# A change to a kernel

A Trainium2 kernel in Tile for eight cores. Each change is traced through the code before it is run; then its result is given, and at the end why.

## The inputs

From the reference program:

~~~python
kernel_name = 'mk_seq_postln_d1_jaxref_r4_6d01df'
~~~

The reference program's inputs, by name, type and shape, before any split over the cores:

~~~text
L0_attn_x: bfloat16 [16, 512, 256]
L0_attn_Wq: bfloat16 [256, 256]
L0_attn_bq: bfloat16 [256]
L0_attn_Wk: bfloat16 [256, 256]
L0_attn_bk: bfloat16 [256]
L0_attn_Wv: bfloat16 [256, 256]
L0_attn_bv: bfloat16 [256]
L0_attn_Wo: bfloat16 [256, 256]
L0_attn_bo: bfloat16 [256]
L0_ffn_wqkv: bfloat16 [2, 256, 1536]
L0_ffn_q_scale: bfloat16 [2, 64]
L0_ffn_k_scale: bfloat16 [2, 64]
L0_ffn_wo: bfloat16 [2, 512, 256]
L0_ffn_ln_g: bfloat16 [2, 256]
L0_ffn_ln_b: bfloat16 [2, 256]
L0_ffn_w1: bfloat16 [2, 256, 1364]
L0_ffn_b1: bfloat16 [2, 1364]
L0_ffn_w2: bfloat16 [2, 682, 256]
L0_ffn_b2: bfloat16 [2, 256]
~~~

## The kernel

This version passes the check below.

~~~python
import math
import numpy as np
import ml_dtypes
import concourse.bass as bass
from concourse import mybir
BF = mybir.dt.bfloat16
F32 = mybir.dt.float32
ACT = mybir.ActivationFunctionType
ALU = mybir.AluOpType
AX = mybir.AxisListType
EXPSET = "natural_log_exp_and_others"
def input_shard_spec():
    return {"L0_attn_x": (("core_a", "core_b", "hbm"), None, None)}
def _rope_tables():
    half = np.arange(0, 64, 2, dtype=np.float32)
    inv = 1.0 / 10000.0 ** (half / 64)
    t = np.arange(512, dtype=np.float32)
    fr = t[None, :] * inv[:, None]
    base = (half + 0.4 * 64) / (1.4 * 64)
    power = (t - 256) / 64.0
    sc = base[:, None] ** power[None, :]
    tabs = [np.cos(fr) * sc, np.sin(fr) * sc, np.cos(fr) / sc, np.sin(fr) / sc]
    full = np.stack([np.tile(a, (4, 1)) for a in tabs], axis=1)
    return np.ascontiguousarray(full.astype(ml_dtypes.bfloat16))
def _mats():
    eye = np.eye(128, dtype=np.float32)
    cen = np.eye(256, dtype=np.float32) - 1.0 / 256
    cen = cen.reshape(2, 128, 256).transpose(1, 0, 2).reshape(128, 512)
    one = np.full((128, 128), 1.0 / 256, np.float32)
    blk = np.kron(np.eye(4, dtype=np.float32), np.ones((32, 32), np.float32))
    neg = np.where(np.arange(128)[None, :] < np.arange(128)[:, None], -1e4, 0.0).astype(np.float32)
    return np.ascontiguousarray(np.concatenate([eye, cen, one, blk, neg], axis=1).astype(ml_dtypes.bfloat16))
def kernel(tc, ins, outs):
    nc = tc.nc
    out = outs[0]
    NS = mybir.DependencyInfo(mybir.DependencyClass.NoSync, mybir.DependencyReason.DATA)
    MT = [(m * 128, min(128, 682 - m * 128)) for m in range(6)]
    def after(inst, prevs):
        for p in prevs:
            tc.add_manual_dep(inst.ins, p.ins.name, NS, reason="order")
        return inst
    with tc.sbuf_pool(name="const", bufs=1) as cp, tc.psum_pool(name="ps", bufs=1) as ps, \
            tc.sbuf_pool(name="rot", bufs=2) as rp:
        def sc_tile(shape=(128, 2, 512), dt=F32):
            return ps.tile(list(shape), dt, tag="sc", bufs=2, name="sc")
        def mm_tile(shape=(128, 512), dt=F32):
            return ps.tile(list(shape), dt, tag="mm", bufs=4, name="mm")
        def b10(name):
            return rp.tile([128, 2, 512], BF, name=name, tag="b10", bufs=5)
        def f5(name):
            return rp.tile([128, 512], F32, name=name, tag="f5", bufs=3)
        def b5(name):
            return rp.tile([128, 512], BF, name=name, tag="b5", bufs=4)
        def big(shape, name):
            return rp.tile(shape, BF, name=name, tag="E", bufs=6)
        def ot_tile(shape, name):
            return rp.tile(shape, BF, name=name, tag="ot", bufs=4)
        xn = cp.tile([128, 8, 256], BF, name="xn")
        xsrc = ins["L0_attn_x"][:, :, :].rearrange("b (k p) e -> p (b k) e", p=128)
        mats = cp.tile([128, 1024], BF, name="mats")
        msrc = nc.inline_tensor(_mats(), name="matsc")
        wnat = ot_tile([128, 4, 2, 256], "wnat")
        pA = cp.tile([16, 128], BF, name="pA")
        pB = cp.tile([48, 128], BF, name="pB")
        bvr = cp.tile([1, 256], BF, name="bvr")
        nc.vector.memset(pA[:], 0.0)
        nc.vector.memset(pB[:], 0.0)
        def wsrc4(nm):
            return ins["L0_attn_" + nm][:, :].rearrange("(t p) e -> p t e", p=128)
        nc.sync.dma_start(out=xn[:, 0:2], in_=xsrc[:, 0:2])
        nc.scalar.dma_start(out=mats[:, 0:128], in_=msrc[:, 0:128])
        nc.scalar.dma_start(out=xn[:, 2:4], in_=xsrc[:, 2:4])
        nc.sync.dma_start(out=wnat[:, 0], in_=wsrc4("Wq"))
        nc.scalar.dma_start(out=wnat[:, 1], in_=wsrc4("Wk"))
        for j, nm in enumerate(["bq", "bk"]):
            [nc.sync, nc.scalar][j].dma_start(
                out=pA[4 * j:4 * j + 4].rearrange("g (i r) -> g i r", r=32)[:, :, 0:16],
                in_=ins["L0_attn_" + nm][:].rearrange("(g i d) -> g i d", g=4, i=4))
        nc.sync.dma_start(out=wnat[:, 2], in_=wsrc4("Wv"))
        nc.scalar.dma_start(out=pA[8:10], in_=ins["L0_attn_bo"][:].rearrange("(t p) -> t p", p=128))
        nc.sync.dma_start(out=bvr[:], in_=ins["L0_attn_bv"][:].rearrange("(o n) -> o n", o=1))
        nc.scalar.dma_start(out=wnat[:, 3], in_=wsrc4("Wo"))
        nc.sync.dma_start(out=xn[:, 4:8], in_=xsrc[:, 4:8])
        nc.scalar.dma_start(out=mats[:, 128:1024], in_=msrc[:, 128:1024])
        for j, nm in enumerate(["q_scale", "k_scale"]):
            nc.sync.dma_start(
                out=pB[4 * j:4 * j + 4].rearrange("q (i r) -> q i r", r=32),
                in_=ins["L0_ffn_" + nm][:, :].flatten().rearrange("(q r) -> q r", r=32).unsqueeze(1)
                .to_broadcast([4, 4, 32]))
        for r0, nm in ((8, "b2"), (12, "ln_g"), (16, "ln_b")):
            nc.sync.dma_start(out=pB[r0:r0 + 4],
                              in_=ins["L0_ffn_" + nm][:, :].flatten().rearrange("(q p) -> q p", p=128))
        for l in range(2):
            for hf in range(2):
                r0 = 20 + l * 12 + hf * 6
                nc.sync.dma_start(out=pB[r0:r0 + 5],
                                  in_=ins["L0_ffn_b1"][l, hf * 682:hf * 682 + 640].rearrange("(m p) -> m p", p=128))
                nc.sync.dma_start(out=pB[r0 + 5:r0 + 6, 0:42],
                                  in_=ins["L0_ffn_b1"][l, hf * 682 + 640:hf * 682 + 682].rearrange("(o n) -> o n", o=1))
        rope = big([128, 4, 512], "rope")
        nc.sync.dma_start(out=rope[:], in_=nc.inline_tensor(_rope_tables(), name="ropec")[:, :, :])
        wv2 = cp.tile([128, 2, 2, 512], BF, name="wv2")
        wqk = cp.tile([128, 2, 2, 4, 2, 4, 32], BF, name="wqk")
        wo2 = cp.tile([128, 2, 4, 256], BF, name="wo2")
        w1 = cp.tile([128, 2, 2, 1364], BF, name="w1")
        w2 = cp.tile([128, 2, 6, 256], BF, name="w2")
        ident = mats[:, 0:128]
        cen = mats[:, 128:640].rearrange("p (t e) -> p t e", t=2)
        ones = mats[:, 640:768]
        blk = mats[:, 768:896]
        neg = mats[:, 896:1024].unsqueeze(1).to_broadcast([128, 2, 128])
        one_r = cp.tile([1, 128], BF, name="one_r")
        nc.vector.memset(one_r[:], 1.0)
        nc.scalar.preload_act_table_set(EXPSET)
        x0 = cp.tile([128, 2, 2, 512], BF, name="x0")
        def load_xT(b):
            for t in range(2):
                pt = mm_tile(dt=BF)
                for k in range(4):
                    nc.tensor.transpose(pt[:, k * 128:(k + 1) * 128], xn[:, b * 4 + k, t * 128:(t + 1) * 128], ident)
                nc.vector.tensor_copy(x0[:, t, b], pt[:])
        wT = rp.tile([128, 2, 2, 4, 4, 32], BF, name="wT", tag="hid", bufs=2)
        nc.gpsimd.memset(wT[:, 0], 0.0)
        nc.gpsimd.memset(wT[:, 1], 0.0)
        wvT = cp.tile([128, 2, 256], BF, name="wvT")
        woP = b10("woP")
        woPv = woP[:].rearrange("p t (g i d) -> p t g i d", g=4, i=4)
        woT = cp.tile([128, 4, 256], BF, name="woT")
        def w_T(j):
            for et in range(2):
                pt = mm_tile((128, 256), BF)
                for ot in range(2):
                    nc.tensor.transpose(pt[:, ot * 128:(ot + 1) * 128], wnat[:, j, ot, et * 128:(et + 1) * 128], ident)
                if j < 2:
                    nc.vector.tensor_copy(wT[:, j, et, :, :, 0:16], pt[:].rearrange("p (g i d) -> p g i d", g=4, i=4))
                else:
                    nc.vector.tensor_copy(wvT[:, et], pt[:])
        load_xT(0)
        w_T(0)
        w_T(1)
        colA = cp.tile([128, 16], F32, name="colA")
        colAb = cp.tile([128, 16], BF, name="colAb")
        pt = mm_tile((128, 16), BF)
        nc.tensor.transpose(pt[:, 0:16], pA[:], ident[0:16, 0:16])
        nc.vector.tensor_copy(colA[:], pt[:])
        x1 = cp.tile([128, 2, 2, 514], BF, name="x1")
        xa = cp.tile([128, 2, 2, 514], BF, name="xa")
        x2 = cp.tile([128, 2, 2, 514], BF, name="x2")
        def rstd_of(sq, b_eps=1e-5):
            v = mm_tile()
            for t in range(2):
                nc.tensor.matmul(v[:], lhsT=ones, rhs=sq[:, t], start=t == 0, stop=t == 1)
            ve = f5("ve")
            nc.vector.tensor_scalar(ve[:], v[:], b_eps, None, ALU.add)
            lv = f5("lv")
            nc.scalar.activation(lv[:], ve[:], ACT.Ln)
            r = b5("rstd")
            nc.scalar.activation(r[:], lv[:], ACT.Exp, scale=-0.5)
            return r
        def projA(b):
            qk = []
            vv = rp.tile([128, 4, 16, 32], BF, name="vv", tag="v", bufs=3)
            nc.gpsimd.memset(vv[:], 0.0)
            for g in range(4):
                t = rp.tile([128, 2, 512], BF, name="qk", tag="q", bufs=8)
                for j in range(2):
                    p = mm_tile()
                    for et in range(2):
                        nc.tensor.matmul(p[:], lhsT=wT[:, j, et, g].rearrange("p i d -> p (i d)"),
                                         rhs=x0[:, et, b], start=et == 0, stop=et == 1)
                    nc.vector.tensor_scalar(t[:, j], p[:], colA[:, j * 4 + g:j * 4 + g + 1], None, ALU.add)
                qk.append(t)
            if b == 0:
                w_T(2)
            for k in range(4):
                p = mm_tile((128, 256))
                for et in range(2):
                    nc.tensor.matmul(p[:], lhsT=x0[:, et, b, k * 128:(k + 1) * 128], rhs=wvT[:, et],
                                     start=et == 0, stop=False)
                nc.tensor.matmul(p[:], lhsT=one_r[:, 0:128], rhs=bvr[:], start=False, stop=True)
                nc.vector.tensor_copy(vv[:, k, :, 0:16], p[:].rearrange("p (h d) -> p h d", d=16))
            return qk, vv
        def attnA(qk, vv):
            oT = ot_tile([128, 4, 512], "oT")
            for qh in range(2):
                qsl = slice(qh * 256, qh * 256 + 256)
                es = []
                for k in range(4):
                    e = big([128, 2, 2, 2, 2, 256], "E")
                    ef = e[:].rearrange("p a v u g q -> p (a v u g) q")
                    for a in range(2):
                        for v in range(2):
                            s = sc_tile((128, 2, 2, 256))
                            for g2 in range(2):
                                for u in range(2):
                                    i = 2 * v + u
                                    g = 2 * a + g2
                                    pp = slice(32 * i, 32 * i + 32)
                                    nc.tensor.matmul(s[:, u, g2], lhsT=qk[g][pp, 1, k * 128:(k + 1) * 128],
                                                     rhs=qk[g][pp, 0, qsl], start=True, stop=True)
                            nc.scalar.activation(e[:, a, v].rearrange("p u g q -> p (u g q)"),
                                                 s[:].rearrange("p u g q -> p (u g q)"), ACT.Exp, scale=0.25)
                    z = mm_tile((128, 256))
                    for h in range(16):
                        nc.tensor.matmul(z[:], lhsT=ident, rhs=ef[:, h], start=h == 0, stop=h == 15)
                    lz = rp.tile([128, 256], F32, name="lz", tag="lz", bufs=2)
                    nc.scalar.activation(lz[:], z[:], ACT.Ln)
                    r = rp.tile([128, 256], BF, name="rz", tag="rz", bufs=2)
                    nc.scalar.activation(r[:], lz[:], ACT.Exp, scale=-1.0)
                    for hh in range(2):
                        sl = slice(hh * 8, hh * 8 + 8)
                        nc.vector.tensor_tensor(ef[:, sl], ef[:, sl], r[:].unsqueeze(1).to_broadcast([128, 8, 256]),
                                                ALU.mult)
                    es.append(e)
                for gp in range(2):
                    o = mm_tile((128, 2, 256))
                    for g2 in range(2):
                        g = gp * 2 + g2
                        for k in range(4):
                            for i in range(4):
                                nc.tensor.matmul(o[32 * i:32 * i + 32, g2], lhsT=vv[:, k, g * 4 + i],
                                                 rhs=es[k][:, gp, i // 2, i % 2, g2], start=k == 0, stop=k == 3)
                    nc.vector.tensor_copy(oT[:, gp * 2:gp * 2 + 2, qsl], o[:])
            return oT
        def postA(b, oT):
            y = sc_tile()
            for t in range(2):
                ts = slice(t * 128, t * 128 + 128)
                for g in range(4):
                    nc.tensor.matmul(y[:, t], lhsT=woT[:, g, ts], rhs=oT[:, g], start=g == 0, stop=False)
                for ek in range(2):
                    nc.tensor.matmul(y[:, t], lhsT=cen[:, ek, ts], rhs=x0[:, ek, b], start=False, stop=ek == 1)
            xc = b10("xc")
            sq = b10("sq")
            for t in range(2):
                nc.vector.tensor_scalar(xc[:, t], y[:, t], cbo[:, t:t + 1], None, ALU.add)
            nc.scalar.activation(sq[:], xc[:], ACT.Square)
            r = rstd_of(sq)
            nc.vector.tensor_tensor(x1[:, :, b, 2:514], xc[:], r[:].unsqueeze(1).to_broadcast([128, 2, 512]),
                                    ALU.mult)
        pj0 = projA(0)
        load_xT(1)
        for t in (x1, xa, x2):
            nc.gpsimd.memset(t[:, :, :, 0:2], 0.0)
        nc.gpsimd.memset(woP[:], 0.0)
        nc.gpsimd.tensor_copy(woPv[:, :, :, :, 0:16], wnat[:, 3].rearrange("p t (g i d) -> p t g i d", g=4, i=4))
        for l in range(2):
            wsrc = ins["L0_ffn_wqkv"][l].rearrange("(t p) n -> p t n", p=128)
            for et in range(2):
                wst = b10("wst")
                nc.sync.dma_start(out=wst[:].rearrange("p a b -> p (a b)"), in_=wsrc[:, et, 0:1024])
                src = wst[:].rearrange("p a (s i f r) -> p (a s) i f r", s=2, i=4, f=2)
                for hf in range(2):
                    nc.gpsimd.tensor_copy(wqk[:, l, et, :, hf], src[:, :, :, hf])
            nc.sync.dma_start(out=wv2[:, l], in_=wsrc[:, :, 1024:1536])
            nc.sync.dma_start(out=wo2[:, l], in_=ins["L0_ffn_wo"][l].rearrange("(t p) n -> p t n", p=128))
            nc.sync.dma_start(out=w1[:, l], in_=ins["L0_ffn_w1"][l].rearrange("(t p) n -> p t n", p=128))
            nc.sync.dma_start(out=w2[:, l, 0:5], in_=ins["L0_ffn_w2"][l, 0:640].rearrange("(t p) n -> p t n", p=128))
            nc.sync.dma_start(out=w2[0:42, l, 5], in_=ins["L0_ffn_w2"][l, 640:682])
        cbo = cp.tile([128, 2], F32, name="cbo")
        colB = cp.tile([128, 48], F32, name="colB")
        colBb = cp.tile([128, 48], BF, name="colBb")
        crow = cp.tile([1, 256], BF, name="crow")
        tabs = cp.tile([128, 2, 2, 2, 2, 512], BF, name="tabs")
        b1c = cp.tile([128, 2, 12], F32, name="b1c")
        w2m = cp.tile([128, 6], F32, name="w2m")
        def prepA():
            nc.vector.tensor_copy(colAb[:], colA[:])
            p = mm_tile((128, 2))
            for t in range(2):
                for ek in range(2):
                    nc.tensor.matmul(p[:, t:t + 1], lhsT=cen[:, ek, t * 128:t * 128 + 128], rhs=colAb[:, 8 + ek:9 + ek],
                                     start=ek == 0, stop=ek == 1)
            nc.vector.tensor_copy(cbo[:], p[:])
            for g in range(4):
                p = mm_tile((128, 256))
                for t in range(2):
                    nc.tensor.matmul(p[:], lhsT=woPv[:, t, g].rearrange("p i d -> p (i d)"), rhs=cen[:, t],
                                     start=t == 0, stop=t == 1)
                nc.vector.tensor_copy(woT[:, g], p[:])
        def prepB():
            p = mm_tile((128, 48), BF)
            nc.tensor.transpose(p[:, 0:48], pB[:], ident[0:48, 0:48])
            nc.vector.tensor_copy(colB[:], p[:])
            nc.vector.tensor_copy(colBb[:], p[:])
            for l in range(2):
                for j in range(2):
                    for hf in range(2):
                        s_own = colB[:, j * 4 + l * 2 + hf:j * 4 + l * 2 + hf + 1]
                        s_oth = colB[:, j * 4 + l * 2 + 1 - hf:j * 4 + l * 2 + 2 - hf]
                        nc.vector.tensor_scalar(tabs[:, l, j, 0, hf], rope[:, 2 * j], s_own, None, ALU.mult)
                        nc.vector.tensor_scalar(tabs[:, l, j, 1, hf], rope[:, 2 * j + 1], s_oth,
                                                -1.0 if hf == 0 else 1.0, ALU.mult, ALU.mult)
        def prepF(l):
            bp = mm_tile((128, 12))
            for hf in range(2):
                for m, (m0, mn) in enumerate(MT):
                    c0 = hf * 682 + m0
                    for t in range(2):
                        nc.tensor.matmul(bp[0:mn, hf * 6 + m:hf * 6 + m + 1], lhsT=w1[:, l, t, c0:c0 + mn],
                                         rhs=colBb[:, 16 + l * 2 + t:17 + l * 2 + t], start=t == 0, stop=t == 1)
            for hf in range(2):
                a, c = hf * 6, 20 + l * 12 + hf * 6
                nc.vector.tensor_tensor(b1c[:, l, a:a + 5], bp[:, a:a + 5], colB[:, c:c + 5], ALU.add)
                nc.vector.tensor_tensor(b1c[0:42, l, a + 5:a + 6], bp[0:42, a + 5:a + 6], colB[0:42, c + 5:c + 6],
                                        ALU.add)
            for t in range(2):
                nc.vector.tensor_scalar(w1[:, l, t], w1[:, l, t], colB[:, 12 + l * 2 + t:13 + l * 2 + t], None,
                                        ALU.mult)
        def prepL():
            p = mm_tile((128, 256))
            for t in range(2):
                nc.tensor.matmul(p[0:1], lhsT=colBb[:, 10 + t:11 + t], rhs=cen[:, t], start=t == 0, stop=t == 1)
            nc.vector.tensor_copy(crow[:], p[0:1])
            for n, ks in ((128, slice(0, 5)), (42, slice(5, 6))):
                nc.vector.tensor_reduce(out=w2m[0:n, ks], in_=w2[0:n, 1, ks], axis=AX.X, op=ALU.add)
                nc.vector.tensor_scalar(w2m[0:n, ks], w2m[0:n, ks], 1.0 / 256, None, ALU.mult)
            for k in range(6):
                n = MT[k][1]
                nc.vector.tensor_scalar(w2[0:n, 1, k], w2[0:n, 1, k], w2m[0:n, k:k + 1], None, ALU.subtract)
        def hview(xt, ek, b, a=0, n=512):
            s = 2 if ek == 0 else 1
            return xt[:, ek, b, s + a:s + a + n]
        def qkrot(l, xt, b):
            res = {}
            for g in range(2):
                for j in range(2):
                    p = sc_tile()
                    for hf in range(2):
                        for et in range(2):
                            nc.tensor.matmul(p[:, hf], lhsT=wqk[:, l, et, 2 * j + g, hf].rearrange("p i r -> p (i r)"),
                                             rhs=hview(xt, et, b), start=et == 0, stop=et == 1)
                    sq = b10("sqq")
                    nc.scalar.activation(sq[:], p[:], ACT.Square)
                    ss = mm_tile()
                    for hf in range(2):
                        nc.tensor.matmul(ss[:], lhsT=blk, rhs=sq[:, hf], start=hf == 0, stop=hf == 1)
                    lv = f5("lvq")
                    nc.scalar.activation(lv[:], ss[:], ACT.Ln, scale=65536.0)
                    iv = b5("ivq")
                    nc.scalar.activation(iv[:], lv[:], ACT.Exp, scale=-0.5)
                    qn = b10("qn")
                    for hf in range(2):
                        nc.vector.scalar_tensor_tensor(qn[:, hf], iv[:], 1e12 / 256.0, p[:, hf], ALU.min, ALU.mult)
                    pa = b10("pa")
                    pb = b10("pb")
                    nc.vector.tensor_tensor(pa[:], qn[:], tabs[:, l, j, 0], ALU.mult)
                    for hf in range(2):
                        nc.vector.tensor_tensor(pb[:, hf], qn[:, 1 - hf], tabs[:, l, j, 1, hf], ALU.mult)
                    q = rp.tile([128, 2, 512], BF, tag="q", bufs=8, name="q")
                    nc.vector.tensor_tensor(q[:], pa[:], pb[:], ALU.add)
                    res[(g, j)] = q
            return res
        def vproj(l, xt, b):
            vt = rp.tile([128, 4, 8, 65], BF, name="vt", tag="v", bufs=3)
            nc.gpsimd.memset(vt[:, :, :, 64:65], 1.0)
            for k in range(4):
                p = mm_tile()
                for et in range(2):
                    nc.tensor.matmul(p[:], lhsT=hview(xt, et, b, k * 128, 128), rhs=wv2[:, l, et],
                                     start=et == 0, stop=et == 1)
                nc.scalar.activation(vt[:, k, :, 0:64], p[:].rearrange("p (h d) -> p h d", d=64), ACT.Copy)
            return vt
        def attnB(qs, vt):
            ot = ot_tile([128, 4, 512], "ot")
            for g in range(2):
                e = big([128, 4, 4, 256], "eB")
                for kp in range(2):
                    for ip in range(2):
                        s = sc_tile()
                        for i2 in range(2):
                            sv = s[:, i2].rearrange("p (k q) -> p k q", k=2)[:, :, 0:128]
                            nc.tensor.matmul(sv, lhsT=ident, rhs=neg, start=True, stop=False,
                                             skip_group_check=True)
                        for kk in range(2):
                            kb = kp * 2 + kk
                            w = 256 if kb < 3 else 128
                            for hf in range(2):
                                for i2 in range(2):
                                    pp = slice(32 * (ip * 2 + i2), 32 * (ip * 2 + i2) + 32)
                                    nc.tensor.matmul(s[:, i2, kk * 256:kk * 256 + w],
                                                     lhsT=qs[(g, 1)][pp, hf, kb * 128:kb * 128 + 128],
                                                     rhs=qs[(g, 0)][pp, hf, kb * 128:kb * 128 + w],
                                                     start=False, stop=kk == 1 and hf == 1,
                                                     skip_group_check=True)
                        n = 512 if kp == 0 else 384
                        ev = e[:, ip * 2:ip * 2 + 2, kp * 2:kp * 2 + 2].rearrange("p i k q -> p i (k q)")[:, :, 0:n]
                        nc.scalar.activation(ev, s[:, :, 0:n], ACT.Exp, scale=8.0 * 65536.0)
                for i in range(4):
                    nc.gpsimd.affine_select(out=e[:, i, 0:3, 128:256], in_=e[:, i, 0:3, 128:256],
                                            pattern=[[0, 3], [-1, 128]], compare_op=ALU.is_ge, fill=0.0, base=0,
                                            channel_multiplier=1)
                for w in range(4):
                    o = mm_tile((128, 4, 65))
                    for i in range(4):
                        h = g * 4 + i
                        nc.tensor.matmul(o[:, i], lhsT=e[:, i, w, 0:128], rhs=vt[:, w, h],
                                         start=True, stop=w == 0)
                        if w > 0:
                            nc.tensor.matmul(o[:, i], lhsT=e[:, i, w - 1, 128:256], rhs=vt[:, w - 1, h],
                                             start=False, stop=True)
                    r = rp.tile([128, 4], F32, name="rb", tag="rb", bufs=4)
                    nc.vector.reciprocal(r[:], o[:, :, 64])
                    nc.vector.tensor_tensor(
                        ot[:, w, g * 256:(g + 1) * 256].rearrange("p (i d) -> p i d", d=64), o[:, :, 0:64],
                        r[:].unsqueeze(2).to_broadcast([128, 4, 64]), ALU.mult)
            return ot
        def woB(l, b, ot, xt, xo):
            oTb = ot_tile([128, 4, 512], "oTb")
            for c in range(4):
                pt = mm_tile(dt=BF)
                for w in range(4):
                    nc.tensor.transpose(pt[:, w * 128:(w + 1) * 128], ot[:, w, c * 128:(c + 1) * 128], ident)
                nc.vector.tensor_copy(oTb[:, c], pt[:])
            for t in range(2):
                ts = slice(t * 128, t * 128 + 128)
                y = mm_tile()
                for c in range(4):
                    nc.tensor.matmul(y[:], lhsT=wo2[:, l, c, ts], rhs=oTb[:, c], start=c == 0, stop=c == 3)
                nc.vector.tensor_tensor(xo[:, t, b, 2:514], y[:], xt[:, t, b, 2:514], ALU.add)
        def lnB(b, xi):
            hc = sc_tile()
            for t in range(2):
                for ek in range(2):
                    nc.tensor.matmul(hc[:, t], lhsT=cen[:, ek, t * 128:t * 128 + 128], rhs=hview(xi, ek, b),
                                     start=ek == 0, stop=ek == 1)
            sq = b10("sq")
            nc.scalar.activation(sq[:], hc[:], ACT.Square)
            r = rstd_of(sq)
            hn = rp.tile([128, 2, 512], BF, tag="hn", bufs=2, name="hn")
            nc.vector.tensor_tensor(hn[:], hc[:], r[:].unsqueeze(1).to_broadcast([128, 2, 512]), ALU.mult)
            return hn
        def w1mm(l, hn, c0, mn):
            p = mm_tile()
            for t in range(2):
                nc.tensor.matmul(p[0:mn], lhsT=w1[:, l, t, c0:c0 + mn], rhs=hn[:, t], start=t == 0, stop=t == 1)
            return p
        def ffn1(l, b, hn):
            hid = rp.tile([128, 6, 512], BF, tag="hid", bufs=2, name="hid")
            nc.vector.memset(hid[:, 5], 0.0)
            for m, (m0, mn) in enumerate(MT):
                p = w1mm(l, hn, 682 + m0, mn)
                if m % 2:
                    nc.vector.tensor_scalar(hid[0:mn, m], p[0:mn], b1c[0:mn, l, 6 + m:7 + m], None, ALU.add)
                else:
                    nc.scalar.activation(hid[0:mn, m], p[0:mn], ACT.Identity, bias=b1c[0:mn, l, 6 + m:7 + m])
            with tc.high_priority():
                gi = nc.scalar.activation(hid[:], hid[:], ACT.Gelu)
                after(nc.scalar.preload_act_table_set(EXPSET), [gi])
            for m, (m0, mn) in enumerate(MT):
                p = w1mm(l, hn, m0, mn)
                nc.vector.scalar_tensor_tensor(hid[0:mn, m], p[0:mn], b1c[0:mn, l, m:m + 1], hid[0:mn, m],
                                               ALU.add, ALU.mult)
            return hid
        def ffn2(b, hid, xi, xo):
            for t in range(2):
                ts = slice(t * 128, t * 128 + 128)
                y = mm_tile()
                for m, (m0, mn) in enumerate(MT):
                    nc.tensor.matmul(y[:], lhsT=w2[0:mn, 0, m, ts], rhs=hid[0:mn, m], start=m == 0, stop=m == 5)
                nc.vector.scalar_tensor_tensor(xo[:, t, b, 2:514], y[:], colB[:, 8 + t:9 + t], xi[:, t, b, 2:514],
                                               ALU.add, ALU.add)
        def attn(l, b, xt, xo):
            qs = qkrot(l, xt, b)
            vt = vproj(l, xt, b)
            ot = attnB(qs, vt)
            woB(l, b, ot, xt, xo)
        fin = xn
        dst = out[:, :, :].rearrange("(c b) (k p) e -> p c (b k) e", c=8, p=128)
        def last(b, hid):
            for kp in range(2):
                ys = []
                mv = rp.tile([128, 2, 2], F32, name="mv")
                for k2 in range(2):
                    k = kp * 2 + k2
                    y = mm_tile((128, 256))
                    ys.append(y)
                    tsl = slice(k * 128, k * 128 + 128)
                    for m, (m0, mn) in enumerate(MT):
                        nc.tensor.matmul(y[:], lhsT=hid[0:mn, m, tsl], rhs=w2[0:mn, 1, m], start=m == 0, stop=False)
                    for t in range(2):
                        nc.tensor.matmul(y[:], lhsT=xa[:, t, b, 2 + k * 128:130 + k * 128], rhs=cen[:, t],
                                         start=False, stop=False)
                        nc.tensor.matmul(y[:], lhsT=x1[:, t, b, 2 + k * 128:130 + k * 128], rhs=cen[:, t],
                                         start=False, stop=False)
                    nc.tensor.matmul(y[:], lhsT=one_r[:, 0:128], rhs=crow[:], start=False, stop=True)
                    st = rp.tile([128, 6], F32, name="st")
                    nc.vector.bn_stats(out=st[:], in_=y[:])
                    nc.vector.bn_aggr(out=mv[:, k2], in_=st[:])
                ve = rp.tile([128, 2], F32, name="vef")
                nc.vector.tensor_scalar(ve[:], mv[:, :, 1], 1e-5, None, ALU.add)
                lv = rp.tile([128, 2], F32, name="lvf")
                nc.scalar.activation(lv[:], ve[:], ACT.Ln)
                rs = rp.tile([128, 2], F32, name="rsf")
                nc.scalar.activation(rs[:], lv[:], ACT.Exp, scale=-0.5)
                for k2 in range(2):
                    nc.vector.tensor_scalar(fin[:, b * 4 + kp * 2 + k2], ys[k2][:], mv[:, k2, 0:1], rs[:, k2:k2 + 1],
                                            ALU.subtract, ALU.mult)
        def sends(pieces):
            ev = [big([128, 8, 512], "ev") for _ in pieces]
            with tc.collective(replica_groups=[list(range(8))], shared_outs=[e[:] for e in ev],
                               sems=len(pieces)) as cc:
                for i, s in enumerate(pieces):
                    inc = cc.remote_dma_broadcast_einops(
                        ev[i][:], fin[:, 2 * s:2 * s + 2].rearrange("p k e -> p (k e)"), remote_sem=cc.sems[i],
                        repeat="R p f -> S p R f")
                    cc.wait_inc(cc.sems[i], inc, acquire=[ev[i][:]])
            for i, s in enumerate(pieces):
                for k in range(2):
                    [nc.sync, nc.scalar][k].dma_start(
                        out=dst[:, :, 2 * s + k], in_=ev[i][:].rearrange("p c (k e) -> p c k e", k=2)[:, :, k])
        prepA()
        oT = attnA(*pj0)
        pj1 = projA(1)
        postA(0, oT)
        prepB()
        oT = attnA(*pj1)
        attn(0, 0, x1, xa)
        prepF(0)
        hid = ffn1(0, 0, lnB(0, xa))
        ffn2(0, hid, xa, x2)
        postA(1, oT)
        attn(0, 1, x1, xa)
        prepF(1)
        prepL()
        hid = ffn1(0, 1, lnB(1, xa))
        ffn2(1, hid, xa, x2)
        attn(1, 0, x2, xa)
        hid = ffn1(1, 0, lnB(0, xa))
        last(0, hid)
        sends([0, 1])
        attn(1, 1, x2, xa)
        hid = ffn1(1, 1, lnB(1, xa))
        last(1, hid)
        sends([2, 3])
~~~

## The check

Each version is built for the chip and then run in the instruction-level simulator with its race detector on. The run must end, and the outputs must be finite and agree with the reference within bounds. A version can fail by a data race, a semaphore race, a deadlock, NaN or inf, wrong values, a read of memory that it has not written, or a refusal by the build. The simulator fills memory that was never written with NaN and refuses most reads of bytes that still belong to an earlier tile. Tile gives a tile its slot at its first write; tiles of one tag take their slots in the order in which the code first writes them, while other ready work may be reordered; a deadlock over slots is found when the kernel is built. The race detector takes semaphore waits and drains, with what follows from them, as order. Queue order serves between TensorE's matmuls and transposes, except in the row-tile case below; on another engine it does not order a compute instruction's write after an earlier compute instruction's read, whatever the distance. It also counts as data races, when nothing orders them, two engines on one PSUM bank and 32-partition quadrant, reads included; two matmuls from different row tiles of one tiling mode into one bank and quadrant; and two Pool instructions in which different Q7 cores both read or both write the same 16 partitions, the cores being counted from each operand's start partition. A wait on an engine's compute instruction covers its earlier compute instructions. Most reads of SBUF or PSUM bytes last written under another tensor's name are refused, padding included.

## Change 1, to the kernel above

~~~diff
--- before.py
+++ after.py
@@ -112,13 +112,13 @@
         one_r = cp.tile([1, 128], BF, name="one_r")
         nc.vector.memset(one_r[:], 1.0)
         nc.scalar.preload_act_table_set(EXPSET)
-        x0 = cp.tile([128, 2, 2, 512], BF, name="x0")
+        x0 = [cp.tile([128, 2, 512], BF, name="x0") for _ in range(2)]
         def load_xT(b):
             for t in range(2):
                 pt = mm_tile(dt=BF)
                 for k in range(4):
                     nc.tensor.transpose(pt[:, k * 128:(k + 1) * 128], xn[:, b * 4 + k, t * 128:(t + 1) * 128], ident)
-                nc.vector.tensor_copy(x0[:, t, b], pt[:])
+                nc.vector.tensor_copy(x0[b][:, t], pt[:])
         wT = rp.tile([128, 2, 2, 4, 4, 32], BF, name="wT", tag="hid", bufs=2)
         nc.gpsimd.memset(wT[:, 0], 0.0)
         nc.gpsimd.memset(wT[:, 1], 0.0)
@@ -143,9 +143,9 @@
         pt = mm_tile((128, 16), BF)
         nc.tensor.transpose(pt[:, 0:16], pA[:], ident[0:16, 0:16])
         nc.vector.tensor_copy(colA[:], pt[:])
-        x1 = cp.tile([128, 2, 2, 514], BF, name="x1")
-        xa = cp.tile([128, 2, 2, 514], BF, name="xa")
-        x2 = cp.tile([128, 2, 2, 514], BF, name="x2")
+        x1 = [cp.tile([128, 2, 514], BF, name="x1") for _ in range(2)]
+        xa = [cp.tile([128, 2, 514], BF, name="xa") for _ in range(2)]
+        x2 = [cp.tile([128, 2, 514], BF, name="x2") for _ in range(2)]
         def rstd_of(sq, b_eps=1e-5):
             v = mm_tile()
             for t in range(2):
@@ -167,7 +167,7 @@
                     p = mm_tile()
                     for et in range(2):
                         nc.tensor.matmul(p[:], lhsT=wT[:, j, et, g].rearrange("p i d -> p (i d)"),
-                                         rhs=x0[:, et, b], start=et == 0, stop=et == 1)
+                                         rhs=x0[b][:, et], start=et == 0, stop=et == 1)
                     nc.vector.tensor_scalar(t[:, j], p[:], colA[:, j * 4 + g:j * 4 + g + 1], None, ALU.add)
                 qk.append(t)
             if b == 0:
@@ -175,7 +175,7 @@
             for k in range(4):
                 p = mm_tile((128, 256))
                 for et in range(2):
-                    nc.tensor.matmul(p[:], lhsT=x0[:, et, b, k * 128:(k + 1) * 128], rhs=wvT[:, et],
+                    nc.tensor.matmul(p[:], lhsT=x0[b][:, et, k * 128:(k + 1) * 128], rhs=wvT[:, et],
                                      start=et == 0, stop=False)
                 nc.tensor.matmul(p[:], lhsT=one_r[:, 0:128], rhs=bvr[:], start=False, stop=True)
                 nc.vector.tensor_copy(vv[:, k, :, 0:16], p[:].rearrange("p (h d) -> p h d", d=16))
@@ -229,19 +229,19 @@
                 for g in range(4):
                     nc.tensor.matmul(y[:, t], lhsT=woT[:, g, ts], rhs=oT[:, g], start=g == 0, stop=False)
                 for ek in range(2):
-                    nc.tensor.matmul(y[:, t], lhsT=cen[:, ek, ts], rhs=x0[:, ek, b], start=False, stop=ek == 1)
+                    nc.tensor.matmul(y[:, t], lhsT=cen[:, ek, ts], rhs=x0[b][:, ek], start=False, stop=ek == 1)
             xc = b10("xc")
             sq = b10("sq")
             for t in range(2):
                 nc.vector.tensor_scalar(xc[:, t], y[:, t], cbo[:, t:t + 1], None, ALU.add)
             nc.scalar.activation(sq[:], xc[:], ACT.Square)
             r = rstd_of(sq)
-            nc.vector.tensor_tensor(x1[:, :, b, 2:514], xc[:], r[:].unsqueeze(1).to_broadcast([128, 2, 512]),
+            nc.vector.tensor_tensor(x1[b][:, :, 2:514], xc[:], r[:].unsqueeze(1).to_broadcast([128, 2, 512]),
                                     ALU.mult)
         pj0 = projA(0)
         load_xT(1)
-        for t in (x1, xa, x2):
-            nc.gpsimd.memset(t[:, :, :, 0:2], 0.0)
+        for t in x1 + xa + x2:
+            nc.gpsimd.memset(t[:, :, 0:2], 0.0)
         nc.gpsimd.memset(woP[:], 0.0)
         nc.gpsimd.tensor_copy(woPv[:, :, :, :, 0:16], wnat[:, 3].rearrange("p t (g i d) -> p t g i d", g=4, i=4))
         for l in range(2):
@@ -320,7 +320,7 @@
                 nc.vector.tensor_scalar(w2[0:n, 1, k], w2[0:n, 1, k], w2m[0:n, k:k + 1], None, ALU.subtract)
         def hview(xt, ek, b, a=0, n=512):
             s = 2 if ek == 0 else 1
-            return xt[:, ek, b, s + a:s + a + n]
+            return xt[b][:, ek, s + a:s + a + n]
         def qkrot(l, xt, b):
             res = {}
             for g in range(2):
@@ -417,7 +417,7 @@
                 y = mm_tile()
                 for c in range(4):
                     nc.tensor.matmul(y[:], lhsT=wo2[:, l, c, ts], rhs=oTb[:, c], start=c == 0, stop=c == 3)
-                nc.vector.tensor_tensor(xo[:, t, b, 2:514], y[:], xt[:, t, b, 2:514], ALU.add)
+                nc.vector.tensor_tensor(xo[b][:, t, 2:514], y[:], xt[b][:, t, 2:514], ALU.add)
         def lnB(b, xi):
             hc = sc_tile()
             for t in range(2):
@@ -458,7 +458,7 @@
                 y = mm_tile()
                 for m, (m0, mn) in enumerate(MT):
                     nc.tensor.matmul(y[:], lhsT=w2[0:mn, 0, m, ts], rhs=hid[0:mn, m], start=m == 0, stop=m == 5)
-                nc.vector.scalar_tensor_tensor(xo[:, t, b, 2:514], y[:], colB[:, 8 + t:9 + t], xi[:, t, b, 2:514],
+                nc.vector.scalar_tensor_tensor(xo[b][:, t, 2:514], y[:], colB[:, 8 + t:9 + t], xi[b][:, t, 2:514],
                                                ALU.add, ALU.add)
         def attn(l, b, xt, xo):
             qs = qkrot(l, xt, b)
@@ -479,9 +479,9 @@
                     for m, (m0, mn) in enumerate(MT):
                         nc.tensor.matmul(y[:], lhsT=hid[0:mn, m, tsl], rhs=w2[0:mn, 1, m], start=m == 0, stop=False)
                     for t in range(2):
-                        nc.tensor.matmul(y[:], lhsT=xa[:, t, b, 2 + k * 128:130 + k * 128], rhs=cen[:, t],
+                        nc.tensor.matmul(y[:], lhsT=xa[b][:, t, 2 + k * 128:130 + k * 128], rhs=cen[:, t],
                                          start=False, stop=False)
-                        nc.tensor.matmul(y[:], lhsT=x1[:, t, b, 2 + k * 128:130 + k * 128], rhs=cen[:, t],
+                        nc.tensor.matmul(y[:], lhsT=x1[b][:, t, 2 + k * 128:130 + k * 128], rhs=cen[:, t],
                                          start=False, stop=False)
                     nc.tensor.matmul(y[:], lhsT=one_r[:, 0:128], rhs=crow[:], start=False, stop=True)
                     st = rp.tile([128, 6], F32, name="st")
~~~

### Trace

1. The hunks, in order.
- `x0` goes from one [128, 2, 2, 512] tile to a list of two [128, 2, 512] tiles, both `name="x0"`, from `cp` (`bufs=1`). `load_xT` writes `x0[b][:, t]`.
- `x1`, `xa`, `x2` become lists of two [128, 2, 514] tiles, each pair under one name, from `cp`.
- `projA`, two places: the rhs is `x0[b][:, et]`, the lhsT is `x0[b][:, et, k*128:...]`.
- `postA`: the rhs is `x0[b][:, ek]`, and the result goes to `x1[b][:, :, 2:514]`.
- The pad memsets loop over `x1 + xa + x2`, which is six tiles, on columns 0:2.
- `hview`, `woB`, `ffn2` and `last` index `[b]` first.
- PSUM tags, `rp` tags, semaphores and the collective are untouched.

2. Indices. The old `x0[:, et, b]` is [128, 512], and so is `x0[b][:, et]`. The old `x1[:, :, b, 2:514]` is [128, 2, 512], as is the new slice. `hview` with ek=1 starts at column 1 and reads 1:513; with ek=0 it reads 2:514. Both lie inside 514. Column 1 is written by the memset of 0:2 on each of the six tiles. Operands stay BF in SBUF with dim 0 as the partition. The shapes are right everywhere.

3. Space. The four old tensors took 4096 + 3 × 4112 bytes per partition. Eight separate tiles would take the same total, and four shared slots would take half. Nothing grows, so space is not at risk.

4. How many slots do the two tiles of a pair have? `const` is opened with `bufs=1`. None of the new calls gives a `tag=`, so the tag falls to the name, and both tiles of a pair carry the same one: "x0", "x1", "xa", "x2". Tiles of one tag share `bufs` slots, here one. The second tile of each pair gets its slot at its first write, and only after every accessor of the first tile is done. Other `cp` names occur once, so this sharing is new.

5. `x0`. `x0[0]` is written in `load_xT(0)` and last read in `postA(0)` by `rhs=x0[b][:, ek]`. `x0[1]` is first written in `load_xT(1)`, directly after `projA(0)`. Does `postA(0)` need `x0[1]`? Its y is an `sc` tile; its inputs are `woT`, `oT` of `attnA(*pj0)`, `cen` and `x0[0]`. None comes from batch 1.

6. Slots held meanwhile in step 5. The two `pt` tiles of `load_xT(1)` can be transposed and then wait for their copies, holding two of the four `mm` slots. The other two serve `prepA` and `attnA(*pj0)`, whose `mm` tiles (`z`, `o`) are written and freed one after another. `projA(1)`'s `mm` tiles wait for `x0[1]`, and stand in the code before `postA`'s `v`; but the reads of `x0[0]` go to `y`, which has the `sc` tag. The previous `sc` tiles are those of `attnA(*pj0)`, which free up. So with ready work reordered, y completes, `x0[0]` is released and `x0[1]` follows. This pair delays the work without closing a cycle.

7. `x1`. First writes are the memsets in `for t in x1 + xa + x2`: `x1[0]`, then `x1[1]`. The accessors of `x1[0]` are: memset, `postA(0)`, `attn(0, 0, x1, xa)` (`qkrot`, `vproj`, and `woB` through `xt[b]`), and `last(0, hid)`, by `lhsT=x1[b][:, t, 2 + k * 128:130 + k * 128]`. So the slot is free for `x1[1]` only after the last of the four k blocks in `last(0)`.

8. Who needs `x1[1]`? `postA(1, oT)` writes it and `attn(0, 1, x1, xa)` reads it. In the code both stand before `attn(1, 0, x2, xa)`, `ffn1(1, 0, ...)` and `last(0, hid)`. Could the batch 0 work run ahead, as it did for `x0`? Data dependences allow it in part: `attn(1, 0)` reads `x2[0]`, from `ffn2(0, ...)`, and writes `xa[0]`. The slots of shared tags have to be tested.

9. The `sc` tag has `bufs=2`, and its tiles are first written in code order. The code order from there is: `postA(1)`'s y; `attn(0, 1)`'s `qkrot` p for g=0, j=0, then (0,1), (1,0), (1,1); eight s tiles of its `attnB` (g 2 × kp 2 × ip 2); hc of `lnB(1, xa)`; then `attn(1, 0)`'s `qkrot` p.
- y of `postA(1)` needs `x0[1]` and goes through; xc, sq and r follow, and the `tensor_tensor` into `x1[1]` stops for its slot.
- p for (0,0) of `attn(0, 1)` is first written by a matmul with `rhs=hview(xt, et, b)` on `x1[1]`. It has no data, so it is not written.
- p for (0,0) of `attn(1, 0)` is a later tile of the same tag, and cannot be first written before it.

10. The circle: `x1[1]`'s slot waits for `last(0)`. `last(0)` waits for `hid` from `ffn1(1, 0, lnB(0, xa))`, which waits for `xa[0]` from `attn(1, 0)`, whose `qkrot` needs an `sc` tile. That tile waits for the `sc` tile of `attn(0, 1)`, which waits for `x1[1]`. No step of this depends on timing. Reordering other ready work cannot break it, because the order of first writes within a tag is fixed.

11. `xa`. `xa[0]` is accessed until `last(0)` (`lhsT=xa[b]...`), and `xa[1]` is first written by the memset loop and then by `woB` of `attn(0, 1)`. `lnB(1, xa)`'s hc, an `sc` tile, needs `xa[1]` and precedes the `sc` tiles of `attn(1, 0)`. This is a second circle of the same kind.

12. `x2`. `x2[0]` is last read by `woB` of `attn(1, 0)`. `x2[1]` is written by `ffn2(1, hid, xa, x2)`, whose `mm` tiles y come before those of `attn(1, 0)`. The matmuls into y need no `x2`, but the evacuations do. Both y tiles (t=0, 1) stay held, leaving two `mm` slots. This pair alone need not block, and it does not change the finding.

13. Would a read of another tile's bytes come first? No: Tile holds the second tile back until the first is released, so no instruction touches the slot early. A data race is excluded for the same reason, since the waits are there and simply cannot all be met.

14. Weighing. Indexing, shapes, pad columns and space are sound. The certain fault is that two live tiles per name share a single slot in `const`. For `x1` and `xa` the first tile's last reader comes after work that needs the second tile, through the ordered `sc` tag. The forecast is a deadlock over slots, found while the kernel is built. The remaining doubt is only whether an explicit name without a tag serves as the tag; the default tag points that way.

Verdict before the run: it deadlocks (chance of passing: 5 in 100).

### Result

The version deadlocked.

~~~text
concourse.bass_interp.DeadlockException: Deadlock detected!
Tile x1_189 (needed by I-273, InstMemset from kernel.py::244) is waiting for a slot of tag 'x1' (without tag= or offset=, a tile's tag is its name) of pool 'const' (bufs=1); all of that tag's slots are held by x1_188.
Tile xa_191 (needed by I-275, InstMemset from kernel.py::244) is waiting for a slot of tag 'xa' (without tag= or offset=, a tile's tag is its name) of pool 'const' (bufs=1); all of that tag's slots are held by xa_190.
Tile x2_193 (needed by I-277, InstMemset from kernel.py::244) is waiting for a slot of tag 'x2' (without tag= or offset=, a tile's tag is its name) of pool 'const' (bufs=1); all of that tag's slots are held by x2_192.
Tile hid_3323 (needed by I-3324, InstMemset from kernel.py::440) is waiting for a slot of tag 'hid' (without tag= or offset=, a tile's tag is its name) of pool 'rot' (bufs=2); all of that tag's slots are held by hid_2384, hid_2816.
If the tiles on a line above must be live at the same time, raise bufs= for their tag or give some of them another tag.
Core 0, ins I-1976, InstMatmult from kernel.py::331 deadlocked waiting for instruction I-1974, InstTensorTensor from kernel.py::239 to complete in instruction I-1976
Core 0, ins I-1977, InstMatmult from kernel.py::331 deadlocked waiting for instruction I-273, InstMemset from kernel.py::244 to complete in instruction I-1977
Core 0, ins I-1977, InstMatmult from kernel.py::331 deadlocked waiting for instruction I-1974, InstTensorTensor from kernel.py::239 to complete in instruction I-1977
Core 0, ins I-1977, InstMatmult from kernel.py::331 deadlocked waiting for instruction I-1976, InstMatmult from kernel.py::331 to start in instruction I-1977
Core 0, ins I-1978, InstMatmult from kernel.py::331 deadlocked waiting for instruction I-1977, InstMatmult from kernel.py::331 to start in instruction I-1978
[cut]
~~~

## Trying a fix

Steps 7 to 10 found this fault, and step 11 its twin. The message's x1_189, xa_191 and x2_193, needed by I-273, I-275 and I-277, are the second tiles of their pairs, each shut out of its one slot by x1_188, xa_190 or x2_192. The hid line is likely a consequence.

~~~diff
--- before.py
+++ after.py
@@ -113,5 +113,5 @@
         nc.vector.memset(one_r[:], 1.0)
         nc.scalar.preload_act_table_set(EXPSET)
-        x0 = [cp.tile([128, 2, 512], BF, name="x0") for _ in range(2)]
+        x0 = [cp.tile([128, 2, 512], BF, tag="x0", bufs=2, name="x0") for _ in range(2)]
         def load_xT(b):
             for t in range(2):
@@ -144,7 +144,7 @@
         nc.tensor.transpose(pt[:, 0:16], pA[:], ident[0:16, 0:16])
         nc.vector.tensor_copy(colA[:], pt[:])
-        x1 = [cp.tile([128, 2, 514], BF, name="x1") for _ in range(2)]
-        xa = [cp.tile([128, 2, 514], BF, name="xa") for _ in range(2)]
-        x2 = [cp.tile([128, 2, 514], BF, name="x2") for _ in range(2)]
+        x1 = [cp.tile([128, 2, 514], BF, tag="x1", bufs=2, name="x1") for _ in range(2)]
+        xa = [cp.tile([128, 2, 514], BF, tag="xa", bufs=2, name="xa") for _ in range(2)]
+        x2 = [cp.tile([128, 2, 514], BF, tag="x2", bufs=2, name="x2") for _ in range(2)]
         def rstd_of(sq, b_eps=1e-5):
             v = mm_tile()
~~~

Two slots per tag hold both tiles of each pair throughout, so no second tile waits for a first, and the batch order of the original returns. The new risk is space: six tiles of 2056 bytes pad to 2080, 12480 in all against 12384 for three padded tiles, 96 more. Counting both pools gives about 212736 of about 212800 bytes per partition, which is tight but fits. The hid tag had enough slots before the change. Chance of passing: 88 in 100.

The patched version passed the check.

The run confirms that two slots per tag end the waits and that both pools still fit; the total of about 212736 bytes is a count that the run does not print. The patch cures the fault and gives up nothing of the change beyond some padding. The patched version was not run on a chip. No run tested the `x0` hunk alone, so its need is not proven; the code shows no other place to mend.

## Why change 1 failed

The deciding rule is Tile's default: without `tag=` or `offset=` a tile's tag is its name, and tiles of one tag share that tag's `bufs` slots, which without `bufs=` on the tile are as many as the pool's, one in `const`. Splitting a tensor into tiles of one name therefore gives no new slot. Before the change one tile under each name held both batches, so no batch had to be released before the other could be written.

On a chip. The build stops while the instructions are being ordered, so no program exists and nothing reaches a chip.

The trace in hindsight. The cause is the one forecast: steps 4 and 7 to 10 hold, and they decide the case. The message settles the doubt left in step 14. It also agrees with steps 5 and 6, as `x0` is in no waiting line. The second circle, in step 11, fits the printed wait for `xa`, but no run tested it alone; in the patched version its tag has two slots. Step 12's view that `x2` alone need not block stays untested, since its printed wait may only follow from the others. The trace did not foresee the `hid` line, likely a consequence, as it is gone in the patched version with that tag untouched. Step 3's equal total leaves out padding, which adds 96 bytes per partition.

To carry over. When one tile is split into a list of tiles created under one name, count the tiles that must be live together against the slots of that name's tag. Then check whether the first tile's last reader comes after work that needs the second.
